# A change to a kernel

A Trainium2 kernel in raw Bass. Each change is traced through the code before it is run; then its result is given, and at the end why.

## The inputs

The reference program's inputs, by name, type and shape:

~~~text
r_dense_features: float32 [2048, 128]
ids: int32 [2048, 26]
tbl_0: float32 [1250, 128]
tbl_1: float32 [12500, 128]
tbl_2: float32 [1250, 128]
tbl_3: float32 [1250, 128]
tbl_4: float32 [125000, 128]
tbl_5: float32 [1250, 128]
tbl_6: float32 [1000, 128]
tbl_7: float32 [1000, 128]
tbl_8: float32 [1250, 128]
tbl_9: float32 [1000, 128]
tbl_10: float32 [12500, 128]
tbl_11: float32 [12500, 128]
tbl_12: float32 [1000, 128]
tbl_13: float32 [1250, 128]
tbl_14: float32 [1000, 128]
tbl_15: float32 [1000, 128]
tbl_16: float32 [1250, 128]
tbl_17: float32 [1000, 128]
tbl_18: float32 [1000, 128]
tbl_19: float32 [1250, 128]
tbl_20: float32 [1000, 128]
tbl_21: float32 [1000, 128]
tbl_22: float32 [12500, 128]
tbl_23: float32 [1250, 128]
tbl_24: float32 [12500, 128]
tbl_25: float32 [12500, 128]
W_top1: float32 [479, 512]
b_top1: float32 [512]
W_top2: float32 [512, 256]
b_top2: float32 [256]
W_top3: float32 [256, 1]
~~~

## The kernel

This version passes the check below. Parts that the changes do not touch are left out, as marked.

~~~python
import concourse.bass as bass
from concourse import mybir
from contextlib import ExitStack
BATCH = 2048
DIM = 128
TABLE_ROWS = [1250, 12500, 1250, 1250, 125000, 1250, 1000, 1000, 1250, 1000, 12500, 12500, 1000,
              1250, 1000, 1000, 1250, 1000, 1000, 1250, 1000, 1000, 12500, 1250, 12500, 12500]
N_TABLES = len(TABLE_ROWS)
FEATURES = N_TABLES + 1
HIDDEN1 = 512
HIDDEN2 = 256
TILE = 128
N_TILES = BATCH // TILE
SLOTS = 2
GROUPS = N_TILES // SLOTS
GCOLS = SLOTS * TILE
LAST = GROUPS - 1
N_ONEHOT = 10
ONEHOTS = [N_ONEHOT] * GROUPS
SMALL = min(TABLE_ROWS)
ONEHOT_TABLES = [f for f in range(N_TABLES) if TABLE_ROWS[f] == SMALL][:N_ONEHOT]
TABLE_ORDER = [f for f in range(N_TABLES) if f not in ONEHOT_TABLES] + ONEHOT_TABLES
N_RESIDENT = min(ONEHOTS)
GATHERED_TABLES = TABLE_ORDER[:N_TABLES - N_RESIDENT]
N_GATHERED = len(GATHERED_TABLES)
SPLIT = 1 + N_TABLES - N_ONEHOT
OH_ROWS = 8
OH_PARTS = SMALL // OH_ROWS
ONEHOT_BUFS = 3
AHEAD = 2
SHARED = ONEHOT_BUFS - 1
LATE_TABLES = 2
N_SPLIT = N_ONEHOT - LATE_TABLES
LOAD_PARTS = 112
PER_BANK = 512 // TILE
BATCHES = [[min(PER_BANK, N_TABLES - x - i) for i in range(0, N_TABLES - x, PER_BANK)] for x in ONEHOTS]
BATCH_SIZES = [size for q in range(GROUPS) for b in range(SLOTS) for size in BATCHES[q]]
EMB_SLOTS = 6
PACK = 4
GMM = TILE // PACK
CHUNK = 8
CHUNKS = GMM // CHUNK
PAIR_G = FEATURES - 1
HALVES = 2
PER_HALF = PACK // HALVES
ROWS = 128 // HALVES
GRAM_M = PER_HALF * PAIR_G
LAST_ROWS = 128 // PACK
GRAM_ROWS = (HALVES - 1) * ROWS + GRAM_M
PER_PAIR = 2
ONEHOTS_AT = [sum(ONEHOTS[:q]) for q in range(GROUPS + 1)]
COPIES_AT = [sum(-(-x // 2) for x in ONEHOTS[:q]) for q in range(GROUPS + 1)]
BATCHES_AT = [SLOTS * sum(len(sizes) for sizes in BATCHES[:q]) for q in range(GROUPS + 1)]
BLOCK = 3
PAIR_KT = 3
BLOCKS = [(0, 0, 0), (12, 0, 78), (24, 0, 120),
          (3, 1, 0), (15, 1, 69), (18, 1, 102),
          (6, 2, 0), (9, 2, 60), (21, 2, 111)]
KT_BLOCKS = [[m for m in BLOCKS if m[1] == kt] for kt in range(PAIR_KT)]
BLOCKS.sort()
KT_ROWS = [127, 126, 126, 128]
BIAS_ROW = 126
# ... lines 63 to 65 left out
N_MOVES = len(BLOCKS)
def block_size(f):
    return min(BLOCK, PAIR_G - f), PAIR_G - f
def pair_row(f, g):
    place = [0] + [t + 1 for t in TABLE_ORDER]
    i, j = sorted((place[f], place[g + 1]))
    return i * (2 * FEATURES - i - 1) // 2 + j - i - 1
def first_table(q):
    return N_ONEHOT - ONEHOTS[q]
def table_of(q, i):
    return (N_SPLIT + i) % N_ONEHOT if q == 0 else first_table(q) + i
def onehot_place(q, i):
    return i % ONEHOT_BUFS if i % ONEHOT_BUFS == SHARED else (i % ONEHOT_BUFS + q) % SHARED
def place_free(q, i):
    if i >= ONEHOT_BUFS:
        return ONEHOTS_AT[q] + i - ONEHOT_BUFS + 1
    if q == 0:
        return 0
    return ONEHOTS_AT[q - 1] + 1 + max(k for k in range(ONEHOTS[q - 1]) if onehot_place(q - 1, k) == onehot_place(q, i))
def early_onehots(q):
    return 1 if q == 2 else 2
def batch_at(q, b, i=0):
    return BATCHES_AT[q] + b * len(BATCHES[q]) + i
def batch_slot(n):
    slot = n % EMB_SLOTS
    return slot, sum(BATCH_SIZES[k] for k in range(slot, n + 1, EMB_SLOTS))
def bank_uses(bank, n):
    return len(range(bank, n, 2))
def batches_after(q, i):
    n = len(BATCHES[q])
    return [k for k in range(n) if max(0, ONEHOTS[q] - 1 - n + k) == i]
def build(nc, dense_t, ids, ids_t, tables, w1, w2, b2, w3, scratch, out):
    fp32 = mybir.dt.float32
    fp32r = mybir.dt.float32r
    i32 = mybir.dt.int32
    ALU = mybir.AluOpType
    ACT = mybir.ActivationFunctionType
# ... lines 103 to 105 left out
    with ctx:
        def sb(name, shape, dt=fp32):
            return ctx.enter_context(nc.sbuf_tensor(name, shape, dt))
        def pb(name, shape):
            return ctx.enter_context(nc.psum_tensor(name, shape, fp32))
        def sem(name):
            return ctx.enter_context(nc.semaphore(name))
        def over(name, shape):
            with nc.sbuf_tensor(name + "_raw", shape, fp32) as raw:
                pass
            return raw, sb(name + "_low", shape, fp32r)
        def under(name, shape):
            return ctx2.enter_context(nc.sbuf_tensor(name, shape, fp32))
        ids_all = sb("ids_all", [128, N_TILES, N_GATHERED], i32)
        ids_by_table = sb("ids_by_table", [128, N_ONEHOT, GCOLS], i32)
        emb = sb("emb", [128, EMB_SLOTS, PER_BANK, DIM])
        featT = sb("featT", [128, SLOTS * GMM * HALVES, FEATURES, PER_HALF])
        gram = sb("gram", [GRAM_ROWS, SLOTS, PER_HALF, PAIR_G, GMM])
        with ExitStack() as ctx2:
            last_gram = under("last_gram", [PAIR_G, PAIR_G, TILE])
        table_high = sb("table_high", [OH_PARTS, N_ONEHOT, OH_ROWS * DIM], fp32r)
        table_raw, table_low = over("table", [OH_PARTS, N_ONEHOT, OH_ROWS * DIM])
        row_id_int = sb("row_id_int", [128, OH_ROWS], i32)
        row_id = sb("row_id", [128, OH_ROWS])
        ident_r = sb("ident_r", [N_ONEHOT, N_ONEHOT], fp32r)
        x1 = sb("x1", [128, KT1, GCOLS])
        with nc.sbuf_tensor("ids_cast", [N_ONEHOT, GCOLS], fp32r) as ids_cast:
            pass
        x1_high = sb("x1_high", [128, KT1, GCOLS], fp32r)
        x1_low = sb("x1_low", [128, KT1, GCOLS], fp32r)
        h2 = sb("h2", [128, M2, GCOLS])
        h2_part = sb("h2_part", [128, GCOLS])
        h2_sum = sb("h2_sum", [128, GCOLS])
        ones = sb("ones", [128, 1])
        y = sb("y", [128, N_TILES])
        w1_high = sb("w1_high", [128, KT1, HIDDEN1], fp32r)
        w1_raw, w1_low = over("w1", [128, KT1, HIDDEN1])
        w2_high = sb("w2_high", [128, M1, HIDDEN2], fp32r)
        w2_raw, w2_low = over("w2", [128, M1, HIDDEN2])
        w3_sb = sb("w3_sb", [128, M2])
        b2_sb = sb("b2_sb", [128, M2])
        ident = sb("ident", [128, 128])
        onehot_own = sb("onehot_own", [128, SHARED, OH_ROWS, GCOLS], fp32r)
        with ExitStack() as ctx3:
            h1_high = ctx3.enter_context(nc.sbuf_tensor("h1_high", [128, M1, GCOLS], fp32r))
            h1_low = ctx3.enter_context(nc.sbuf_tensor("h1_low", [128, M1, GCOLS], fp32r))
        onehot_shared = sb("onehot_shared", [128, OH_ROWS, GCOLS], fp32r)
        onehots = [onehot_own[:, k, :, :] for k in range(SHARED)] + [onehot_shared[:, :, :]]
        ps_t = [pb(f"ps_t{i}", [128, PER_BANK * TILE]) for i in range(2)]
# ... lines 155 to 157 left out
        ps_m = [pb(f"ps_m{i}", [128, 512]) for i in range(2)]
# ... lines 159 to 168 left out
        vectors_loaded = sem("vectors_loaded")
        ident_ready = sem("ident_ready")
        row_ids_made = sem("row_ids_made")
        row_ids_cast = sem("row_ids_cast")
        rows_placed = sem("rows_placed")
        ids_casted = sem("ids_casted")
        ids_spread = sem("ids_spread")
        setup_done = sem("setup_done")
        table_loaded = [sem(f"table_loaded{i}") for i in range(N_ONEHOT)]
        table_high_made = sem("table_high_made")
        table_low_made = sem("table_low_made")
        table_in_bank = [sem(f"table_in_bank{h}") for h in range(2)]
        weights_loaded = [sem(f"weights_loaded{i}") for i in range(2)]
        late_high_made = sem("late_high_made")
        late_low_made = sem("late_low_made")
        onehot_made = sem("onehot_made")
        onehot_used = sem("onehot_used")
        products_copied = sem("products_copied")
        transposed = sem("transposed")
# ... lines 188 to 213 left out
        out_stored = sem("out_stored")
        def features(f, n, b=None):
            pairs = TILE // PER_HALF
            m = slice(0, SLOTS * pairs) if b is None else slice(b * pairs, (b + 1) * pairs)
            return featT[:, m, f:f + n, :].rearrange("d m f i -> d f m i")
        def onehot_rows(q, i, n):
            at = i % PER_PAIR * GCOLS
            return ps_p[(COPIES_AT[q] + i // PER_PAIR) % 2][:, at:at + n * GCOLS]
        def transposed_batch(q, b, i):
            n = batch_at(q, b, i)
            k = BATCH_SIZES[n]
            src = ps_t[n % 2][:, 0:k * TILE]
            return features(1 + i * PER_BANK, k, b), src.rearrange("d (f m i) -> d f m i", f=k, i=PER_HALF)
        def tile_cols(b):
            return slice(b * TILE, (b + 1) * TILE)
        def gram_copy(b, c):
            n = b * CHUNKS + c
            src = ps_g[n % 2][0:GRAM_ROWS, :, 0:GRAM_M].rearrange("p k (g i) -> p i g k", i=PER_HALF)
            return gram[:, b, :, :, c * CHUNK:(c + 1) * CHUNK], src
        def last_gram_copy(c, s):
            at = s * GMM + c * CHUNK
            src = ps_g[c % 2][s * LAST_ROWS:s * LAST_ROWS + PAIR_G, :, 0:PAIR_G]
            return last_gram[:, :, at:at + CHUNK], src.rearrange("f k g -> f g k")
        def stored_block(q, b, j):
            at = b * TILE + j * GMM
            first, i = j // PER_HALF * ROWS, j % PER_HALF
            return scratch[q % 2, :, :, at:at + GMM], gram[first + i:first + GRAM_M:PER_HALF, b, i, :, :]
        def packed_block(q, cols, f, kt, row):
            n, g = block_size(f)
            return x1[row:row + n * g, kt, cols], scratch[q % 2, f:f + n, f:PAIR_G, cols]
        def last_block(f, kt, row):
            n, g = block_size(f)
            return x1[row:row + n * g, kt, tile_cols(1)], last_gram[f:f + n, f:PAIR_G, :]
        def h_bank(m):
            return ps_m[m % 2][:, 0:GCOLS]
# ... lines 249 to 256 left out
        WEIGHT_PARTS = [(0, k, k + 1) for k in range(KT1)] + [(1, k, k + 2) for k in range(0, M1, 2)]
        WEIGHTS_AFTER, WEIGHTS_AHEAD = [3, 5, 7, 9], [3, 5, 8, 9]
        N_LATE = 2 * LATE_TABLES + len(WEIGHT_PARTS)
        def late_table(n):
            table, part = N_SPLIT + n // 2, table_halves[n % 2]
            return (ps_m[1][0:OH_PARTS, :], table_raw[:, table, part], table_high[:, table, part],
                    table_low[:, table, part])
        def late_weights(n):
            w, first, last = WEIGHT_PARTS[n]
            _, raw, high, low = weights[w]
            k = slice(first, last)
            return (ps_m[1][:, :].rearrange("p (k n) -> p k n", k=last - first), raw[:, k, :], high[:, k, :],
                    low[:, k, :])
        def group_ids(q, first, last):
            src = ids_t[q:q + 1, first * GCOLS:last * GCOLS].to_broadcast([128, (last - first) * GCOLS])
            return ids_by_table[:, first:last, :].rearrange("p i s -> p (i s)"), src
        block = ctx.enter_context(nc.Block())
        @block.sync
        def _(sp):
            def load_ids(q, part):
                first, last = ((0, ONEHOT_BUFS), (ONEHOT_BUFS, ONEHOTS[q]))[part]
                at = first_table(q)
                sp.dma_start(*group_ids(q, at + first, at + last)).then_inc(group_ids_loaded[part], 16)
            sp.dma_start(ids_all[:, :, :].rearrange("p t f -> p (t f)"), ids_v).then_inc(ids_loaded, 16)
            for i in range(N_ONEHOT):
                table = table_of(0, i)
                src = tables[ONEHOT_TABLES[table]].rearrange("(p k) d -> p (k d)", k=OH_ROWS)
                for p in (slice(0, LOAD_PARTS), slice(LOAD_PARTS, OH_PARTS)):
                    sp.dma_start(table_raw[p, table, :], src[p, :]).then_inc(table_loaded[table], 16)
            sp.wait_ge(ids_casted, 1)
            load_ids(1, 0)
            for n, (src, raw, _, _) in enumerate(weights):
                sp.dma_start(raw[:, :, :], src).then_inc(weights_loaded[n], 16)
            load_ids(1, 1)
            def store_gram(q, b):
                sp.wait_ge(gram_copied, CHUNKS * (SLOTS * q + b + 1))
                if q > 1:
                    sp.wait_ge(x1_packed, 16 * N_MOVES * (q - 1))
                for j in range(PACK):
                    sp.dma_start(*stored_block(q, b, j)).then_inc(gram_stored[b], 16)
            def pack_x1(q):
                if q > 0:
                    sp.wait_ge(x1_high_made, q)
                    sp.wait_ge(x1_low_made, q)
                for b in range(SLOTS):
                    sp.wait_ge(gram_stored[b], 16 * PACK * (q + 1))
                for move in BLOCKS:
                    sp.dma_start(*packed_block(q, slice(0, GCOLS), *move)).then_inc(x1_packed, 16)
            def load_dense(q):
                sp.wait_ge(dense_copied, q)
                sp.wait_ge(dense_high, q)
                sp.wait_ge(dense_low, q)
                sp.dma_start(x1[:, PAIR_KT, :], dense_t[:, q * GCOLS:(q + 1) * GCOLS]).then_inc(dense_loaded, 16)
            for q in range(LAST):
                if q > 0:
                    sp.wait_ge(onehot_made, ONEHOTS_AT[q] + ONEHOT_BUFS)
                    load_ids(q + 1, 0)
                    sp.wait_ge(onehot_made, ONEHOTS_AT[q + 1])
                    load_ids(q + 1, 1)
                store_gram(q, 0)
                load_dense(q + 1)
                store_gram(q, 1)
                pack_x1(q)
            store_gram(LAST, 0)
            sp.wait_ge(x1_high_made, LAST)
            sp.wait_ge(x1_low_made, LAST)
            sp.wait_ge(gram_stored[0], 16 * PACK * GROUPS)
            for kt in range(PAIR_KT - 1):
                for move in KT_BLOCKS[kt]:
                    sp.dma_start(*packed_block(LAST, tile_cols(0), *move)).then_inc(last_x1_packed[0][kt], 16)
            sp.wait_ge(last_gram_copied[0], CHUNKS)
            sp.wait_ge(last_gram_copied[1], CHUNKS)
            for kt, move in ((0, KT_BLOCKS[0][1]), (0, KT_BLOCKS[0][2]), (1, KT_BLOCKS[1][1]), (2, KT_BLOCKS[2][2])):
                sp.dma_start(*last_block(*move)).then_inc(last_x1_packed[1][kt], 16)
            sp.wait_ge(y_copied, LAST)
            sp.dma_start(out_v, y[:, :]).then_inc(out_stored, 16)
            sp.wait_ge(out_stored, 16)
        @block.gpsimd
        def _(pool):
            pool.memset(ident[:, :], 0.0).then_inc(ident_ready, 1)
            pool.wait_ge(ident_ready, 1)
            pool.affine_select(out=ident[:, :], in_=ident[:, :], compare_op=ALU.not_equal, fill=1.0,
                               base=0, pattern=[[-1, 128]], channel_multiplier=1).then_inc(ident_ready, 1)
            pool.iota(row_id_int[:, :], pattern=[[1, OH_ROWS]], base=0, channel_multiplier=OH_ROWS)\
                .then_inc(row_ids_made, 1)
            pool.wait_ge(ids_loaded, 16)
            for t in range(N_TILES):
                q, b = t // SLOTS, t % SLOTS
                for i, size in enumerate(BATCHES[q]):
                    n = batch_at(q, b, i)
                    slot, _ = batch_slot(n)
                    if n >= EMB_SLOTS:
                        pool.wait_ge(transposed, n - EMB_SLOTS + 1)
                    for k in range(size):
                        f = i * PER_BANK + k
                        pool.indirect_dma_start(
                            out=emb[:, slot, k, :], out_offset=None, in_=tables[GATHERED_TABLES[f]][:, :],
                            in_offset=bass.IndirectOffsetOnAxis(ap=ids_all[:, t, f:f + 1], axis=0),
                        ).then_inc(gathered[slot], 16)
            pool.wait_ge(x1_high_made, LAST)
            pool.wait_ge(x1_low_made, LAST)
            pool.wait_ge(gram_stored[0], 16 * PACK * GROUPS)
            for move in KT_BLOCKS[PAIR_KT - 1]:
                pool.dma_start(*packed_block(LAST, tile_cols(0), *move)).then_inc(last_x1_packed[0][PAIR_KT - 1], 16)
            pool.wait_ge(last_gram_copied[0], CHUNKS)
            pool.wait_ge(last_gram_copied[1], CHUNKS)
            for kt in range(PAIR_KT):
                pool.dma_start(*last_block(*KT_BLOCKS[kt][0])).then_inc(last_x1_pool[kt], 16)
        @block.tensor
        def _(pe):
            def spread_ids(i):
                table = table_of(0, i)
                nc.tensor.matmul(ps_m[i % 2][:, 0:GCOLS], ident_r[:, table:table + 1].to_broadcast([N_ONEHOT, 128]),
                                 ids_cast[:, :], start=True, stop=True).then_inc(ids_spread, 1)
            def onehot_product(q, i):
                table = table_of(q, i)
                n = ONEHOTS_AT[q] + i
                rows = onehots[onehot_place(q, i)][0:OH_PARTS, :, :]
                pair = COPIES_AT[q] + i // PER_PAIR
                if q == 0:
                    if i < LATE_TABLES:
                        pe.wait_ge(table_loaded[table], 32)
                    else:
                        pe.wait_ge(table_high_made, table + 1)
                        pe.wait_ge(table_low_made, 2 * (table + 1))
                if i % PER_PAIR == 0 and pair >= 2:
                    pe.wait_ge(products_copied, pair - 1)
                if q == 1 and table >= N_SPLIT:
                    pe.wait_ge(late_low_made, 2 * (table - N_SPLIT + 1))
                pe.wait_ge(onehot_made, n + 1)
                for k in range(OH_ROWS):
                    dims = slice(k * DIM, (k + 1) * DIM)
                    if q == 0 and i < LATE_TABLES:
                        last = nc.tensor.matmul(onehot_rows(q, i, 1), table_raw[:, table, dims], rows[:, k, :].bitcast(fp32),
                                                start=(k == 0), stop=(k == OH_ROWS - 1))
                        continue
                    for part in (table_high, table_low):
                        last = nc.tensor.matmul(onehot_rows(q, i, 1), part[:, table, dims], rows[:, k, :],
                                                start=(k == 0 and part is table_high),
                                                stop=(k == OH_ROWS - 1 and part is table_low))
                last.then_inc(onehot_used, 1)
                if q == 0 and i + 3 < ONEHOTS[0]:
                    pe.wait_ge(onehot_made, n + 2)
                    spread_ids(i + 3)
            def transpose_batch(q, b, i):
                n = batch_at(q, b, i)
                slot, count = batch_slot(n)
                pe.wait_ge(gathered[slot], 16 * count)
                if n >= 2:
                    pe.wait_ge(bank_copied[n % 2], bank_uses(n % 2, n))
                for k in range(BATCH_SIZES[n]):
                    last = nc.tensor.transpose(ps_t[n % 2][:, k * TILE:(k + 1) * TILE], emb[:, slot, k, :], ident[:, :])
                last.then_inc(transposed, 1)
            def products_and_transposes(q, first=0):
                for i in range(first, ONEHOTS[q]):
                    onehot_product(q, i)
                    for k in batches_after(q, i):
                        transpose_batch(q, 0, k)
            def features_ready(q, b):
                for bank in range(2):
                    pe.wait_ge(bank_copied[bank], bank_uses(bank, batch_at(q, b + 1)))
                if b == 0:
                    pe.wait_ge(dense_copied, q + 1)
                    pe.wait_ge(products_copied, COPIES_AT[q + 1])
            def keep_busy(n):
                for _ in range(n):
                    nc.tensor.matmul(ps_p[1][:, 0:128], ident[:, :], ident[:, :], start=True, stop=True)
            def gram_products(buffer, first):
                for k in range(CHUNK):
                    for h in range(HALVES):
                        m, rows = (first + k) * HALVES + h, slice(h * ROWS, h * ROWS + GRAM_M)
                        last = nc.tensor.matmul(ps_g[buffer][rows, k, 0:GRAM_M],
                                                featT[:, m, 0:PAIR_G, :].rearrange("d f i -> d (f i)"),
                                                featT[:, m, 1:FEATURES, :], start=True, stop=True)
                return last
            def last_gram_products(c):
                for k in range(CHUNK):
                    for j in range(PACK):
                        m, i = (GMM + c * CHUNK + k) * HALVES + j // PER_HALF, j % PER_HALF
                        rows = slice(j * LAST_ROWS, j * LAST_ROWS + PAIR_G)
                        last = nc.tensor.matmul(ps_g[c % 2][rows, k, 0:PAIR_G], featT[:, m, 0:PAIR_G, i],
                                                featT[:, m, 1:FEATURES, i], start=True, stop=True)
                return last
            def gram_chunk(q, b, c):
                n = (SLOTS * q + b) * CHUNKS + c
                if n >= 2:
                    pe.wait_ge(gram_copied, n - 1)
                gram_products(n % 2, b * GMM + c * CHUNK).then_inc(gram_made, 1)
            def last_gram_chunk(c):
                if c >= 2:
                    pe.wait_ge(last_gram_copied[0], c - 1)
                    pe.wait_ge(last_gram_copied[1], c - 1)
                else:
                    pe.wait_ge(gram_copied, SLOTS * CHUNKS * LAST + CHUNKS + c - 1)
                last_gram_products(c).then_inc(gram_made, 1)
            def split_products(out, w_high, w_low, x_high, x_low, first, final):
                nc.tensor.matmul(out, w_high, x_high, start=first, stop=False)
                nc.tensor.matmul(out, w_high, x_low, start=False, stop=False)
                return nc.tensor.matmul(out, w_low, x_high, start=False, stop=final)
            def x1_ready(u):
                pe.wait_ge(x1_high_made, u + 1)
                pe.wait_ge(x1_low_made, u + 1)
                pe.wait_ge(dense_high, u + 1)
                pe.wait_ge(dense_low, u + 1)
                if u == 0:
                    pe.wait_ge(late_low_made, N_LATE)
# ... lines 463 to 473 left out
            def layer1_and_transposes(q):
                for m in range(M1):
                    layer1(q - 1, m)
                    if m >= M1 - 2:
                        transpose_batch(q, 1, m)
            def layer2(u):
                def products(m, kts):
                    w = slice(m * 128, (m + 1) * 128)
                    for kt in kts:
                        last = split_products(h_bank(m), w2_high[:, kt, w], w2_low[:, kt, w],
                                              h1_high[:, kt, :], h1_low[:, kt, :], kt == 0, kt == M1 - 1)
                    return last
# ... lines 486 to 491 left out
            def layer3(u):
                pe.wait_ge(h2_summed, u + 1)
                for b in range(SLOTS):
                    last = nc.tensor.matmul(ps_y[:, b:b + 1], h2_sum[:, tile_cols(b)], ones[:, :], start=True, stop=True)
                last.then_inc(y_made, 1)
            def last_layer1(kt):
                n = KT_ROWS[kt]
                for m in range(M1):
                    if kt == PAIR_KT and m >= 2:
                        pe.wait_ge(h2_copied, M2 * (LAST - 1) + m - 1)
                    w = slice(m * 128, (m + 1) * 128)
                    last = split_products(last_h1_banks[m], w1_high[0:n, kt, w], w1_low[0:n, kt, w],
                                          x1_high[0:n, kt, :], x1_low[0:n, kt, :], kt == PAIR_KT, kt == PAIR_KT - 1)
                    if kt == PAIR_KT - 1:
                        last.then_inc(last_h1_made, 1)
# ... lines 507 to 516 left out
            def last_layer3(kt):
                for b in range(SLOTS):
                    last = nc.tensor.matmul(last_y_banks[b][:, 1:2], h2[:, kt, tile_cols(b)], w3_sb[:, kt:kt + 1],
                                            start=(kt == 0), stop=(kt == M2 - 1))
                return last
            def first_tile(q):
                products_and_transposes(q, AHEAD if q == 1 else 0)
                if q > 1:
                    layer3(q - 2)
                transpose_batch(q, 1, 0)
                features_ready(q, 0)
                for c in range(CHUNKS):
                    gram_chunk(q, 0, c)
                transpose_batch(q, 1, 1)
            pe.wait_ge(ids_casted, 1)
            pe.wait_ge(setup_done, 3)
            for i in range(2):
                spread_ids(i)
            pe.wait_ge(ident_ready, 2)
            keep_busy(6)
            pe.wait_ge(onehot_made, 1)
            spread_ids(2)
            first_tile(0)
            transpose_batch(0, 1, 2)
            onehot_product(1, 0)
            transpose_batch(0, 1, 3)
            for i in range(1, AHEAD):
                onehot_product(1, i)
# ... lines 545 to 561 left out
            layer2(LAST - 1)
            pe.wait_ge(dense_high, GROUPS)
            pe.wait_ge(dense_low, GROUPS)
            last_layer1(PAIR_KT)
            for kt in range(PAIR_KT):
# ... lines 567 to 581 left out
        def _(dve):
            def make_onehot(q, i):
                if q == 0:
                    dve.wait_ge(ids_spread, i + 1)
                    ids_at, rows_at = ps_m[i % 2][:, 0:GCOLS], row_id[:, :]
                else:
                    dve.wait_ge(group_ids_loaded[0 if i < ONEHOT_BUFS else 1], 16 * q)
                    dve.wait_ge(rows_placed, 1)
                    ids_at, rows_at = ids_by_table[:, table_of(q, i), :], ps_rows
                if place_free(q, i) > 0:
                    dve.wait_ge(onehot_used, place_free(q, i))
                if early_onehots(q) <= i < ONEHOT_BUFS and q > 1:
                    dve.wait_ge(h2_copied, M2 * (q - 2) + 1)
                    dve.wait_ge(h2_made, M2 * (q - 1))
                shape = [128, OH_ROWS, GCOLS]
                nc.vector.tensor_tensor(
                    onehots[onehot_place(q, i)], ids_at.unsqueeze(1).to_broadcast(shape),
                    rows_at.unsqueeze(2).to_broadcast(shape), ALU.is_equal).then_inc(onehot_made, 1)
            def make_onehots(q, first, last):
                for i in range(first, last):
                    make_onehot(q, i)
            def copy_transposes(q, i):
                n = batch_at(q, 1, i)
                dve.wait_ge(transposed, n + 1)
                nc.vector.tensor_copy(*transposed_batch(q, 1, i)).then_inc(bank_copied[n % 2], 1)
            def copy_last_gram(c):
                dve.wait_ge(gram_made, SLOTS * CHUNKS * LAST + CHUNKS + c + 1)
                for s in range(PACK // 2, PACK):
                    last = nc.vector.tensor_copy(*last_gram_copy(c, s))
                last.then_inc(last_gram_copied[1], 1)
            def split_x1(q):
                dve.wait_ge(x1_high_made, q + 1)
                at = slice(0, 128), slice(0, PAIR_KT)
                nc.vector.tensor_sub(x1_low[at], x1[at], x1_high[at].bitcast(fp32)).then_inc(x1_low_made, 1)
            def split_dense(q):
                dve.wait_ge(dense_high, q + 1)
                nc.vector.tensor_sub(x1_low[:, PAIR_KT, :], x1[:, PAIR_KT, :],
                                     x1_high[:, PAIR_KT, :].bitcast(fp32)).then_inc(dense_low, 1)
            def split_h1(u, m):
                dve.wait_ge(h1_high_made, M1 * u + m + 1)
                nc.vector.scalar_tensor_tensor(
                    h1_low[:, m, :], h_bank(m), 0.0, h1_high[:, m, :].bitcast(fp32),
                    op0=ALU.max, op1=ALU.subtract).then_inc(h1_low_made, 1)
            def split_last_x1(n, cols, kts):
                dve.wait_ge(last_x1_high, n + 1)
                nc.vector.tensor_sub(x1_low[:, kts, cols], x1[:, kts, cols],
                                     x1_high[:, kts, cols].bitcast(fp32)).then_inc(last_x1_low, 1)
            def sum_h2(u):
                dve.wait_ge(h2_scaled, u + 1)
                dve.wait_ge(y_made, u)
                nc.vector.scalar_tensor_tensor(h2_sum[:, :], h2[:, 1, :], w3_sb[:, 1:2], h2_part[:, :],
                                               op0=ALU.mult, op1=ALU.add).then_inc(h2_summed, 1)
            def split_late_table(n):
                dve.wait_ge(late_high_made, n + 1)
                bank, _, high, low = late_table(n)
                nc.vector.tensor_sub(low, bank, high.bitcast(fp32)).then_inc(late_low_made, 1)
            def split_weights(n):
                dve.wait_ge(late_high_made, 2 * LATE_TABLES + n + 1)
                bank, _, high, low = late_weights(n)
                nc.vector.tensor_sub(low, bank, high.bitcast(fp32)).then_inc(late_low_made, 1)
            def split_table(i):
                for h, part in enumerate(table_halves):
                    dve.wait_ge(table_in_bank[h], i + 1)
                    nc.vector.tensor_sub(table_low[:, i, part], table_banks[h],
                                         table_high[:, i, part].bitcast(fp32)).then_inc(table_low_made, 1)
            dve.wait_ge(row_ids_made, 1)
            nc.vector.tensor_copy(row_id[:, :], row_id_int[:, :]).then_inc(row_ids_cast, 1)
            nc.vector.memset(x1[96:128, 0:PAIR_KT, :], 1.0).then_inc(setup_done, 1)
            nc.vector.memset(ones[:, :], 1.0).then_inc(setup_done, 1)
            dve.wait_ge(ident_ready, 2)
            nc.vector.tensor_copy(ident_r[:, :], ident[0:N_ONEHOT, 0:N_ONEHOT]).then_inc(setup_done, 1)
            dve.wait_ge(first_ids_loaded, 16)
            nc.vector.tensor_copy(ids_cast[:, :], ids_by_table[0:N_ONEHOT, 0, :]).then_inc(ids_casted, 1)
            dve.wait_ge(row_ids_cast, 1)
            make_onehots(0, 0, ONEHOT_BUFS + 1)
            for i in range(N_SPLIT):
                split_table(i)
                if ONEHOT_BUFS + 1 + i < N_ONEHOT:
                    make_onehot(0, ONEHOT_BUFS + 1 + i)
            nc.vector.tensor_copy(ps_rows, row_id_int[:, :]).then_inc(rows_placed, 1)
            make_onehot(1, 0)
            split_late_table(0)
            make_onehot(1, 1)
            copy_transposes(0, 0)
            split_late_table(1)
# ... lines 667 to 701 left out
            split_dense(LAST)
            dve.wait_ge(onehot_used, ONEHOTS_AT[GROUPS])
            for c in range(CHUNKS):
                copy_last_gram(c)
            dve.wait_ge(vectors_loaded, 32)
            for m in range(M2):
                dve.wait_ge(h2_made, M2 * (LAST - 1) + m + 1)
                nc.vector.tensor_scalar(h2[:, m, :], h_bank(m), b2_sb[:, m:m + 1], 0.0, op0=ALU.add, op1=ALU.max)\
                    .then_inc(h2_copied, 1)
            dve.wait_ge(h2_copied, M2 * LAST)
            nc.vector.tensor_scalar(h2_part[:, :], h2[:, 0, :], w3_sb[:, 0:1], None, op0=ALU.mult)\
                .then_inc(h2_scaled, 1)
# ... lines 714 to 717 left out
            for m in range(M1):
                dve.wait_ge(last_h1_high, m + 1)
                nc.vector.scalar_tensor_tensor(
                    h1_low[:, m, :], last_h1_banks[m], 0.0, h1_high[:, m, :].bitcast(fp32),
                    op0=ALU.max, op1=ALU.subtract).then_inc(last_h1_low, 1)
            dve.wait_ge(y_made, LAST)
            dve.wait_ge(last_h2_made, 2)
            nc.vector.tensor_scalar(h2[:, 1, :], last_h2_banks[1], b2_sb[:, 1:2], 0.0, op0=ALU.add, op1=ALU.max)\
                .then_inc(last_h2_copied[1], 1)
        @block.scalar
        def _(act):
            act.dma_start(ids_by_table[0:N_ONEHOT, 0, :], ids_t[0:1, :].rearrange("o (i s) -> (o i) s", i=N_ONEHOT))\
                .then_inc(first_ids_loaded, 16)
            act.dma_start(x1[:, PAIR_KT, :], dense_t[:, 0:GCOLS]).then_inc(dense_loaded, 16)
            with nc.allow_non_contiguous_dma(reason="512 values, once"):
                act.dma_start(b2_sb[:, :], b2.rearrange("(m p) -> p m", p=128)).then_inc(vectors_loaded, 16)
                act.dma_start(w3_sb[:, :], w3.rearrange("(m p) o -> p (m o)", p=128)).then_inc(vectors_loaded, 16)
            def split_table(i):
                act.wait_ge(table_loaded[i], 32)
                nc.scalar.activation(table_high[:, i, :], table_raw[:, i, :], ACT.Copy)\
                    .then_inc(table_high_made, 1)
                for h, part in enumerate(table_halves):
                    if i > 0:
                        act.wait_ge(table_low_made, 2 * (i - 1) + h + 1)
                    nc.scalar.activation(table_banks[h], table_raw[:, i, part], ACT.Copy)\
                        .then_inc(table_in_bank[h], 1)
            def copy_products(q, j):
                n = min(2, ONEHOTS[q] - 2 * j)
                act.wait_ge(onehot_used, ONEHOTS_AT[q] + 2 * j + n)
                nc.scalar.activation(
                    features(SPLIT + table_of(q, 2 * j), n),
                    onehot_rows(q, 2 * j, n).rearrange("d (f m i) -> d f m i", f=n, i=PER_HALF),
                    ACT.Copy).then_inc(products_copied, 1)
            def copy_transposes(q, i):
                n = batch_at(q, 0, i)
                act.wait_ge(transposed, n + 1)
                nc.scalar.activation(*transposed_batch(q, 0, i), ACT.Copy).then_inc(bank_copied[n % 2], 1)
            def split_late(n, bank, raw, high, _):
                if n == 0:
                    act.wait_ge(onehot_made, ONEHOTS[0])
                else:
                    act.wait_ge(late_low_made, n)
                nc.scalar.activation(bank, raw, ACT.Copy)
                nc.scalar.activation(high, raw, ACT.Copy).then_inc(late_high_made, 1)
            def split_late_table(n):
                act.wait_ge(onehot_used, n // 2 + 1)
                split_late(n, *late_table(n))
            def split_weights(n):
                act.wait_ge(weights_loaded[WEIGHT_PARTS[n][0]], 16)
                split_late(2 * LATE_TABLES + n, *late_weights(n))
            def copy_first_half(q):
                act.wait_ge(dense_loaded, 16 * (q + 1))
                for h in range(HALVES):
                    src = x1[:, PAIR_KT, :].rearrange("d (b h i k) -> d b h i k", b=SLOTS, h=HALVES, i=PER_HALF)
                    last = nc.scalar.activation(
                        featT[:, h::HALVES, 0, :].rearrange("d (b k) i -> d b k i", b=SLOTS),
                        src[:, :, h, :, :].rearrange("d b i k -> d b k i"), ACT.Copy)
                last.then_inc(dense_copied, 1)
                for i in range(ONEHOTS[q]):
                    if q == 0 and i < N_SPLIT:
                        split_table(i)
                    if i % 2 == 1 or i == ONEHOTS[q] - 1:
                        copy_products(q, i // 2)
                    for k in batches_after(q, i):
                        copy_transposes(q, k)
                    if q == 0 and i == N_SPLIT - 1:
                        split_late_table(0)
                    if q == 1 and i in WEIGHTS_AHEAD:
                        split_weights(2 + WEIGHTS_AHEAD.index(i))
                if q == 0:
                    split_late_table(1)
            def copy_gram(q, b, c):
                act.wait_ge(gram_made, CHUNKS * (SLOTS * q + b) + c + 1)
                if c == 0 and q > 0:
                    act.wait_ge(gram_stored[b], 16 * PACK * q)
                dst, src = gram_copy(b, c)
                nc.scalar.activation(dst, src, ACT.Copy).then_inc(gram_copied, 1)
            def copy_last_gram(c):
                act.wait_ge(gram_made, SLOTS * CHUNKS * LAST + CHUNKS + c + 1)
                for s in range(PACK // 2):
                    last = nc.scalar.activation(*last_gram_copy(c, s), ACT.Copy)
                last.then_inc(last_gram_copied[0], 1)
            def split_x1(q):
                act.wait_ge(x1_packed, 16 * N_MOVES * (q + 1))
                at = slice(0, 128), slice(0, PAIR_KT)
                nc.scalar.activation(x1_high[at], x1[at], ACT.Copy).then_inc(x1_high_made, 1)
            def split_dense():
                nc.scalar.activation(x1_high[:, PAIR_KT, :], x1[:, PAIR_KT, :], ACT.Copy).then_inc(dense_high, 1)
            def split_last_x1(b, cols, kts):
                for kt in kts:
                    if b == 0:
                        act.wait_ge(last_x1_packed[0][kt], 16 * len(KT_BLOCKS[kt]))
                    else:
                        act.wait_ge(last_x1_packed[1][kt], 16 * (len(KT_BLOCKS[kt]) - 1))
                        act.wait_ge(last_x1_pool[kt], 16)
                at = slice(0, 128), slice(kts[0], kts[-1] + 1), cols
                nc.scalar.activation(x1_high[at], x1[at], ACT.Copy).then_inc(last_x1_high, 1)
            def relu1(u, blocks=range(M1)):
                for m in blocks:
                    act.wait_ge(h1_made, M1 * u + m + 1)
                    nc.scalar.activation(h1_high[:, m, :], h_bank(m), ACT.Relu).then_inc(h1_high_made, 1)
            def relu2(u):
                act.wait_ge(h2_summed, u)
                for m in range(M2):
                    act.wait_ge(h2_made, M2 * u + m + 1)
                    nc.scalar.activation(h2[:, m, :], h_bank(m), ACT.Relu, bias=b2_sb[:, m:m + 1])\
                        .then_inc(h2_copied, 1)
                act.wait_ge(h2_copied, M2 * (u + 1))
                nc.scalar.activation(h2_part[:, :], h2[:, 0, :], ACT.Copy, scale=w3_sb[:, 0:1]).then_inc(h2_scaled, 1)
            def copy_scores(u):
                act.wait_ge(y_made, u + 1)
                nc.scalar.activation(y[:, SLOTS * u:SLOTS * (u + 1)], ps_y, ACT.Copy).then_inc(y_copied, 1)
            for q in range(GROUPS):
                copy_first_half(q)
# ... lines 832 to 853 left out
                if q == 0:
                    split_weights(1)
            act.wait_ge(onehot_used, ONEHOTS_AT[GROUPS])
            for c in range(CHUNKS):
                copy_last_gram(c)
# ... lines 859 to 872 left out
            nc.scalar.activation(h2[:, 0, :], last_h2_banks[0], ACT.Relu, bias=b2_sb[:, 0:1])\
                .then_inc(last_h2_copied[0], 1)
            act.wait_ge(y_made, GROUPS)
            nc.scalar.activation(y[:, SLOTS * (LAST - 1):].rearrange("p (u b) -> p u b", u=2), last_y, ACT.Copy)\
                .then_inc(y_copied, 1)
def w1_rows(a, b1, np):
    rows = np.zeros((KT1, 128, HIDDEN1), a.dtype)
    for f0, kt, row in BLOCKS:
        n, g = block_size(f0)
        for f in range(f0, f0 + n):
            for k in range(f, PAIR_G):
                rows[kt, row + (f - f0) * g + k - f0] = a[pair_row(f, k)]
    rows[0, BIAS_ROW] = b1
    rows[PAIR_KT] = a[FEATURES * (FEATURES - 1) // 2:]
    return rows.reshape(KT1 * 128, HIDDEN1)
def kernel(**inputs):
    import numpy as _np
    import concourse.bacc as _bacc
    from concourse import mybir as _mybir
    from concourse.bass_utils import run_bass_kernel_spmd as _run
    nc = _bacc.Bacc("TRN2", target_bir_lowering=False, num_devices=1)
    by_tile = _np.asarray(inputs["r_dense_features"]).reshape(TILE, N_TILES, DIM).transpose(2, 1, 0)
    inputs["dense_t"] = by_tile.reshape(DIM, BATCH)
    in_packs = _np.arange(TILE).reshape(PACK, GMM).T.reshape(TILE)
    inputs["ids"] = _np.asarray(inputs["ids"]).reshape(TILE, N_TILES, N_TABLES)[in_packs].reshape(BATCH, N_TABLES)
    by_table = inputs["ids"].reshape(TILE, GROUPS, SLOTS, N_TABLES).transpose(3, 1, 2, 0)
    inputs["ids_t"] = by_table[ONEHOT_TABLES].transpose(1, 0, 2, 3).reshape(GROUPS, N_ONEHOT * GCOLS)
    names = ["dense_t", "ids", "ids_t"] + [f"tbl_{f}" for f in range(N_TABLES)]
    names += ["W_top1", "W_top2", "b_top2", "W_top3"]
    arrays, args = {}, {}
    for name in names:
        a = inputs[name]
        if name == "ids":
            a = a[:, GATHERED_TABLES]
        if name == "W_top1":
            a = w1_rows(_np.asarray(a), _np.asarray(inputs["b_top1"]), _np)
        a = _np.ascontiguousarray(a)
        arrays[f"in_{name}_dram"] = a
        args[name] = nc.dram_tensor(f"in_{name}_dram", a.shape, _mybir.dt.from_np(a.dtype), kind="ExternalInput").ap()
    out = nc.dram_tensor("out_0_dram", (BATCH, 1), _mybir.dt.float32, kind="ExternalOutput").ap()
    scratch = nc.dram_tensor("gram_dram", (2, PAIR_G, PAIR_G, GCOLS), _mybir.dt.float32, kind="Internal").ap()
# ... lines 914 to 918 left out
~~~

## The check

Each version is built for the chip and then run in the instruction-level simulator with its race detector on. The run must end, and the outputs must be finite and agree with the reference within bounds. A version can fail by a data race, a semaphore race, a deadlock, NaN or inf, wrong values, a read of memory that it has not written, or a refusal by the build. The simulator fills memory that was never written with NaN and refuses most reads of bytes that still belong to an earlier tile. The race detector takes semaphore waits and drains, with what follows from them, as order. Queue order serves between TensorE's matmuls and transposes, except in the row-tile case below; on another engine it does not order a compute instruction's write after an earlier compute instruction's read, whatever the distance. It also counts as data races, when nothing orders them, two engines on one PSUM bank and 32-partition quadrant, reads included; two matmuls from different row tiles of one tiling mode into one bank and quadrant; and two Pool instructions in which different Q7 cores both read or both write the same 16 partitions, the cores being counted from each operand's start partition. A wait on an engine's compute instruction covers its earlier compute instructions. Most reads of SBUF or PSUM bytes last written under another tensor's name are refused, padding included.

## Change 1, to the kernel above

~~~diff
--- before.py
+++ after.py
@@ -19,21 +19,25 @@
 ONEHOTS = [N_ONEHOT] * GROUPS
 SMALL = min(TABLE_ROWS)
 ONEHOT_TABLES = [f for f in range(N_TABLES) if TABLE_ROWS[f] == SMALL][:N_ONEHOT]
-TABLE_ORDER = [f for f in range(N_TABLES) if f not in ONEHOT_TABLES] + ONEHOT_TABLES
+FIRST_TABLE = 23
+FIRST_ROWS = 2
+TABLE_ORDER = [f for f in range(N_TABLES) if f not in ONEHOT_TABLES + [FIRST_TABLE]] + [FIRST_TABLE] + ONEHOT_TABLES
 N_RESIDENT = min(ONEHOTS)
 GATHERED_TABLES = TABLE_ORDER[:N_TABLES - N_RESIDENT]
 N_GATHERED = len(GATHERED_TABLES)
+GATHERED = [N_GATHERED - (1 if q == 0 else 0) for q in range(GROUPS)]
 SPLIT = 1 + N_TABLES - N_ONEHOT
 OH_ROWS = 8
 OH_PARTS = SMALL // OH_ROWS
 ONEHOT_BUFS = 3
 AHEAD = 2
+FIRST_AFTER = 5
 SHARED = ONEHOT_BUFS - 1
 LATE_TABLES = 2
 N_SPLIT = N_ONEHOT - LATE_TABLES
 LOAD_PARTS = 112
 PER_BANK = 512 // TILE
-BATCHES = [[min(PER_BANK, N_TABLES - x - i) for i in range(0, N_TABLES - x, PER_BANK)] for x in ONEHOTS]
+BATCHES = [[min(PER_BANK, n - i) for i in range(0, n, PER_BANK)] for n in GATHERED]
 BATCH_SIZES = [size for q in range(GROUPS) for b in range(SLOTS) for size in BATCHES[q]]
 EMB_SLOTS = 6
 PACK = 4
@@ -120,6 +124,11 @@
         ids_by_table = sb("ids_by_table", [128, N_ONEHOT, GCOLS], i32)
         emb = sb("emb", [128, EMB_SLOTS, PER_BANK, DIM])
         featT = sb("featT", [128, SLOTS * GMM * HALVES, FEATURES, PER_HALF])
+        with ExitStack() as ctx1:
+            def first(name, shape):
+                return ctx1.enter_context(nc.sbuf_tensor(name, shape, fp32))
+            first_raw = first("first_raw", [OH_PARTS, (OH_ROWS + FIRST_ROWS) * DIM])
+            first_onehot_end = first("first_onehot_end", [128, FIRST_ROWS, GCOLS])
         gram = sb("gram", [GRAM_ROWS, SLOTS, PER_HALF, PAIR_G, GMM])
         with ExitStack() as ctx2:
             last_gram = under("last_gram", [PAIR_G, PAIR_G, TILE])
@@ -127,9 +136,13 @@
         table_raw, table_low = over("table", [OH_PARTS, N_ONEHOT, OH_ROWS * DIM])
         row_id_int = sb("row_id_int", [128, OH_ROWS], i32)
         row_id = sb("row_id", [128, OH_ROWS])
-        ident_r = sb("ident_r", [N_ONEHOT, N_ONEHOT], fp32r)
+        first_id_int = sb("first_id_int", [128, FIRST_ROWS], i32)
+        first_id = sb("first_id", [128, FIRST_ROWS])
+        ident_r = sb("ident_r", [N_ONEHOT + 1, N_ONEHOT + 1], fp32r)
         x1 = sb("x1", [128, KT1, GCOLS])
-        with nc.sbuf_tensor("ids_cast", [N_ONEHOT, GCOLS], fp32r) as ids_cast:
+        with nc.sbuf_tensor("ids_cast", [N_ONEHOT + 1, GCOLS], fp32r) as ids_cast:
+            pass
+        with nc.sbuf_tensor("first_onehot", [128, OH_ROWS, GCOLS], fp32) as first_onehot:
             pass
         x1_high = sb("x1_high", [128, KT1, GCOLS], fp32r)
         x1_low = sb("x1_low", [128, KT1, GCOLS], fp32r)
@@ -175,6 +188,11 @@
         ids_spread = sem("ids_spread")
         setup_done = sem("setup_done")
         table_loaded = [sem(f"table_loaded{i}") for i in range(N_ONEHOT)]
+        first_table_loaded = sem("first_table_loaded")
+        first_ids_spread = sem("first_ids_spread")
+        first_onehot_made = sem("first_onehot_made")
+        first_used = sem("first_used")
+        first_copied = sem("first_copied")
         table_high_made = sem("table_high_made")
         table_low_made = sem("table_low_made")
         table_in_bank = [sem(f"table_in_bank{h}") for h in range(2)]
@@ -267,6 +285,8 @@
             k = slice(first, last)
             return (ps_m[1][:, :].rearrange("p (k n) -> p k n", k=last - first), raw[:, k, :], high[:, k, :],
                     low[:, k, :])
+        first_parts = [(slice(0, OH_ROWS * DIM), slice(0, SMALL), OH_ROWS),
+                       (slice(OH_ROWS * DIM, (OH_ROWS + FIRST_ROWS) * DIM), slice(SMALL, TABLE_ROWS[FIRST_TABLE]), FIRST_ROWS)]
         def group_ids(q, first, last):
             src = ids_t[q:q + 1, first * GCOLS:last * GCOLS].to_broadcast([128, (last - first) * GCOLS])
             return ids_by_table[:, first:last, :].rearrange("p i s -> p (i s)"), src
@@ -279,6 +299,11 @@
                 sp.dma_start(*group_ids(q, at + first, at + last)).then_inc(group_ids_loaded[part], 16)
             sp.dma_start(ids_all[:, :, :].rearrange("p t f -> p (t f)"), ids_v).then_inc(ids_loaded, 16)
             for i in range(N_ONEHOT):
+                if i == FIRST_AFTER:
+                    for part, rows, unit in first_parts:
+                        src = tables[FIRST_TABLE][rows, :].rearrange("(p k) d -> p (k d)", k=unit)
+                        for p in (slice(0, LOAD_PARTS), slice(LOAD_PARTS, OH_PARTS)):
+                            sp.dma_start(first_raw[p, part], src[p, :]).then_inc(first_table_loaded, 16)
                 table = table_of(0, i)
                 src = tables[ONEHOT_TABLES[table]].rearrange("(p k) d -> p (k d)", k=OH_ROWS)
                 for p in (slice(0, LOAD_PARTS), slice(LOAD_PARTS, OH_PARTS)):
@@ -339,6 +364,8 @@
                                base=0, pattern=[[-1, 128]], channel_multiplier=1).then_inc(ident_ready, 1)
             pool.iota(row_id_int[:, :], pattern=[[1, OH_ROWS]], base=0, channel_multiplier=OH_ROWS)\
                 .then_inc(row_ids_made, 1)
+            pool.iota(first_id_int[:, :], pattern=[[1, FIRST_ROWS]], base=SMALL, channel_multiplier=FIRST_ROWS)\
+                .then_inc(row_ids_made, 1)
             pool.wait_ge(ids_loaded, 16)
             for t in range(N_TILES):
                 q, b = t // SLOTS, t % SLOTS
@@ -366,8 +393,20 @@
         def _(pe):
             def spread_ids(i):
                 table = table_of(0, i)
-                nc.tensor.matmul(ps_m[i % 2][:, 0:GCOLS], ident_r[:, table:table + 1].to_broadcast([N_ONEHOT, 128]),
+                nc.tensor.matmul(ps_m[i % 2][:, 0:GCOLS], ident_r[:, table:table + 1].to_broadcast([N_ONEHOT + 1, 128]),
                                  ids_cast[:, :], start=True, stop=True).then_inc(ids_spread, 1)
+            def spread_first_ids():
+                nc.tensor.matmul(ps_t[0][:, 0:GCOLS], ident_r[:, N_ONEHOT:].to_broadcast([N_ONEHOT + 1, 128]),
+                                 ids_cast[:, :], start=True, stop=True).then_inc(first_ids_spread, 1)
+            def first_table_product():
+                pe.wait_ge(first_table_loaded, 64)
+                pe.wait_ge(first_onehot_made, 2)
+                n = OH_ROWS + FIRST_ROWS
+                for k in range(n):
+                    rows = first_onehot[0:OH_PARTS, k, :] if k < OH_ROWS else first_onehot_end[0:OH_PARTS, k - OH_ROWS, :]
+                    last = nc.tensor.matmul(ps_t[1][:, 0:GCOLS], first_raw[:, k * DIM:(k + 1) * DIM], rows,
+                                            start=(k == 0), stop=(k == n - 1))
+                last.then_inc(first_used, 1)
             def onehot_product(q, i):
                 table = table_of(q, i)
                 n = ONEHOTS_AT[q] + i
@@ -402,6 +441,10 @@
                 n = batch_at(q, b, i)
                 slot, count = batch_slot(n)
                 pe.wait_ge(gathered[slot], 16 * count)
+                if n == 0:
+                    pe.wait_ge(first_onehot_made, 2)
+                if n == 1:
+                    pe.wait_ge(first_copied, 1)
                 if n >= 2:
                     pe.wait_ge(bank_copied[n % 2], bank_uses(n % 2, n))
                 for k in range(BATCH_SIZES[n]):
@@ -410,6 +453,8 @@
             def products_and_transposes(q, first=0):
                 for i in range(first, ONEHOTS[q]):
                     onehot_product(q, i)
+                    if q == 0 and i == FIRST_AFTER - 1:
+                        first_table_product()
                     for k in batches_after(q, i):
                         transpose_batch(q, 0, k)
             def features_ready(q, b):
@@ -532,6 +577,7 @@
             pe.wait_ge(setup_done, 3)
             for i in range(2):
                 spread_ids(i)
+            spread_first_ids()
             pe.wait_ge(ident_ready, 2)
             keep_busy(6)
             pe.wait_ge(onehot_made, 1)
@@ -646,14 +692,23 @@
                                          table_high[:, i, part].bitcast(fp32)).then_inc(table_low_made, 1)
             dve.wait_ge(row_ids_made, 1)
             nc.vector.tensor_copy(row_id[:, :], row_id_int[:, :]).then_inc(row_ids_cast, 1)
+            dve.wait_ge(row_ids_made, 2)
+            nc.vector.tensor_copy(first_id[:, :], first_id_int[:, :]).then_inc(row_ids_cast, 1)
             nc.vector.memset(x1[96:128, 0:PAIR_KT, :], 1.0).then_inc(setup_done, 1)
             nc.vector.memset(ones[:, :], 1.0).then_inc(setup_done, 1)
             dve.wait_ge(ident_ready, 2)
-            nc.vector.tensor_copy(ident_r[:, :], ident[0:N_ONEHOT, 0:N_ONEHOT]).then_inc(setup_done, 1)
+            nc.vector.tensor_copy(ident_r[:, :], ident[0:N_ONEHOT + 1, 0:N_ONEHOT + 1]).then_inc(setup_done, 1)
             dve.wait_ge(first_ids_loaded, 16)
-            nc.vector.tensor_copy(ids_cast[:, :], ids_by_table[0:N_ONEHOT, 0, :]).then_inc(ids_casted, 1)
-            dve.wait_ge(row_ids_cast, 1)
-            make_onehots(0, 0, ONEHOT_BUFS + 1)
+            nc.vector.tensor_copy(ids_cast[:, :], ids_by_table[0:N_ONEHOT + 1, 0, :]).then_inc(ids_casted, 1)
+            dve.wait_ge(row_ids_cast, 2)
+            make_onehots(0, 0, ONEHOT_BUFS)
+            dve.wait_ge(first_ids_spread, 1)
+            for place, rows_at in ((first_onehot, row_id), (first_onehot_end, first_id)):
+                shape = [128, rows_at.shape[1], GCOLS]
+                nc.vector.tensor_tensor(
+                    place[:, :, :], ps_t[0][:, 0:GCOLS].unsqueeze(1).to_broadcast(shape),
+                    rows_at[:, :].unsqueeze(2).to_broadcast(shape), ALU.is_equal).then_inc(first_onehot_made, 1)
+            make_onehot(0, ONEHOT_BUFS)
             for i in range(N_SPLIT):
                 split_table(i)
                 if ONEHOT_BUFS + 1 + i < N_ONEHOT:
@@ -726,7 +781,8 @@
                 .then_inc(last_h2_copied[1], 1)
         @block.scalar
         def _(act):
-            act.dma_start(ids_by_table[0:N_ONEHOT, 0, :], ids_t[0:1, :].rearrange("o (i s) -> (o i) s", i=N_ONEHOT))\
+            act.dma_start(ids_by_table[0:N_ONEHOT + 1, 0, :],
+                          ids_t[0:1, :].rearrange("o (i s) -> (o i) s", i=N_ONEHOT + 1))\
                 .then_inc(first_ids_loaded, 16)
             act.dma_start(x1[:, PAIR_KT, :], dense_t[:, 0:GCOLS]).then_inc(dense_loaded, 16)
             with nc.allow_non_contiguous_dma(reason="512 values, once"):
@@ -776,6 +832,11 @@
                 for i in range(ONEHOTS[q]):
                     if q == 0 and i < N_SPLIT:
                         split_table(i)
+                    if q == 0 and i == FIRST_AFTER:
+                        act.wait_ge(first_used, 1)
+                        nc.scalar.activation(features(SPLIT - 1, 1),
+                                             ps_t[1][:, 0:GCOLS].rearrange("d (f m i) -> d f m i", f=1, i=PER_HALF),
+                                             ACT.Copy).then_inc(first_copied, 1)
                     if i % 2 == 1 or i == ONEHOTS[q] - 1:
                         copy_products(q, i // 2)
                     for k in batches_after(q, i):
@@ -896,7 +957,7 @@
     in_packs = _np.arange(TILE).reshape(PACK, GMM).T.reshape(TILE)
     inputs["ids"] = _np.asarray(inputs["ids"]).reshape(TILE, N_TILES, N_TABLES)[in_packs].reshape(BATCH, N_TABLES)
     by_table = inputs["ids"].reshape(TILE, GROUPS, SLOTS, N_TABLES).transpose(3, 1, 2, 0)
-    inputs["ids_t"] = by_table[ONEHOT_TABLES].transpose(1, 0, 2, 3).reshape(GROUPS, N_ONEHOT * GCOLS)
+    inputs["ids_t"] = by_table[ONEHOT_TABLES + [FIRST_TABLE]].transpose(1, 0, 2, 3).reshape(GROUPS, -1)
     names = ["dense_t", "ids", "ids_t"] + [f"tbl_{f}" for f in range(N_TABLES)]
     names += ["W_top1", "W_top2", "b_top2", "W_top3"]
     arrays, args = {}, {}
~~~

### Trace

1. The hunks in order.
 - Constants: `FIRST_TABLE = 23`, `FIRST_ROWS = 2`, a new `TABLE_ORDER`, `GATHERED`, `FIRST_AFTER = 5`, `BATCHES`.
 - SBUF: `first_raw` and `first_onehot_end` under `gram`; `first_id_int`, `first_id`; `ident_r` and `ids_cast` grow to 11; `first_onehot` is a second block opened and closed after `ids_cast`.
 - Five semaphores; `first_parts`.
 - SP: four loads of table 23. Pool: a second iota.
 - PE: `spread_first_ids` into `ps_t[0]`, `first_table_product` into `ps_t[1]`, two waits in `transpose_batch`, and the calls.
 - DVE: a cast of `first_id`, wider copies, two compares into `first_onehot` and `first_onehot_end`.
 - ACT: an 11-row id load; a copy from `ps_t[1]`.
 - Host: `ids_t` gets 11 tables.

2. Do the constants agree? `TABLE_ROWS[23]` is 1250, SMALL is 1000, OH_PARTS is 125. The first part has 1000 = 125 × 8 rows, the second 250 = 125 × 2. N_GATHERED stays 16 and index 15 is table 23. For q = 0 the batches are [4, 4, 4, 3]; for later q, [4, 4, 4, 4]. There are still four per tile, so the batch counts stand. `features(SPLIT - 1, 1)` names feature 16 = 1 + 15, the one the short batch leaves. `pair_row` uses the same `TABLE_ORDER`. These agree.

3. Are the new row ids right? The first iota gives 8p + k and the second `base=SMALL, channel_multiplier=FIRST_ROWS`, so 1000 + 2p + k. The loads put row 8p + k, and 1000 + 2p + k, on partition p. Partitions 125 to 127 of the compares are not read by the product, which takes `0:OH_PARTS`. The cast waits `row_ids_made` 2, and the compares come after `row_ids_cast` 2. The values match the loaded layout.

4. Id load and spreading: `ids_t` row 0 holds 11 × 256 values, rearranged to 11 rows. `ident_r` is 11 by 11, and column 10 picks row 10. `group_ids` slices only up to table 10 of the row, still legal. The 11 rows of `ids_by_table[.., 0, :]` are cast before `ids_casted`, for which SP waits ahead of `load_ids(1, 0)`. Closed by that wait.

5. Banks. `spread_first_ids` writes `ps_t[0]`; DVE waits `first_ids_spread` 1, reads it twice, raising `first_onehot_made` to 2; `transpose_batch` for n = 0 waits for 2 before writing that bank. `ps_t[1]` is written by the product, read by ACT after `first_used`, and batch 1 waits `first_copied` 1. No printed access to either bank is left unordered.

6. Can these waits form a cycle? `batches_after(0, i)` gives batch 0 after i = 5, batch 1 after i = 6. The new product follows i = 4. ACT copies at i = 5, before `copy_products(0, 2)`, which PE feeds without needing that copy first. `first_table_loaded` reaches 64 from four loads queued before the sixth one-hot table. DVE waits `first_ids_spread`, which PE issues before any product. No cycle shows.

7. `first_raw` is 10 × 128 × 4 = 5120 B and `first_onehot_end` 2048 B, 7168 in all, under `gram` of 2 × 2 × 26 × 32 × 4 = 13312 B. The first write of `gram` waits `gram_made`, and the new product is earlier on PE, whose matmuls complete in program order by the Trainium skill's account of TensorE. Closed.

8. Where does `first_onehot` lie? `ids_cast` is opened after `x1` and closed by `pass`; `first_onehot` is then opened with nothing allocated between, and closed too; then `x1_high`. The helper `over` relies on the same reuse: a closed block's start goes to the next tensor. So `ids_cast` (11 partitions, bytes 0 to 1023) and `first_onehot` (128 partitions, bytes 0 to 8191) begin at one address. `first_onehot[0:11, 0, :]` covers all of `ids_cast`. Is `ids_cast` dead when DVE writes it?

9. Its readers are `spread_first_ids` and `spread_ids(i)`. PE issues spreads 0 and 1, the first-id spread, and 2 before the products. The rest come from `if q == 0 and i + 3 < ONEHOTS[0]: pe.wait_ge(onehot_made, n + 2); spread_ids(i + 3)`, so spread 3 follows product 0, and spread 9 follows product 6. Seven reads of `ids_cast` remain.

10. DVE runs `make_onehots(0, 0, ONEHOT_BUFS)`, the third waiting `ids_spread` 3, then waits `first_ids_spread` 1, then writes `first_onehot`. Those waits cover PE through spread 2 only. Nothing makes DVE wait for `ids_spread` 4 until `make_onehot(0, 3)`, which stands after both new compares.

11. Does PE wait for DVE instead? Spread 3 waits `onehot_made` 2, the second one-hot; spread 4 waits 3, the third. The new compares come after the third and increment only `first_onehot_made`, for which PE first waits after product 4. So the write of `first_onehot` and the reads by spreads 3 and 4 have no order in either direction. It is a write by DVE against a read by PE on partitions 0 to 10, with no semaphore path between.

12. What of the later reads? Spread 5 follows product 2 and waits `onehot_made` 4, made by `make_onehot(0, 3)`, behind the compares on DVE. That read is ordered after the write, and finds bytes written under the name `first_onehot`: zeros and ones instead of ids. It would be refused, on every schedule, if the run reached it.

13. Which is met earlier? On PE, spreads 3 and 4 precede spread 5, and the compare precedes the increment that spread 5 waits for. Thus the unordered pair has taken place before spread 5 may start. The pair is unordered whatever the timing. If spread 3 or 4 happens to run late, the refusal for a foreign name could show at that read instead.

14. Remaining places. `x1_high` and `x1_low` later cover the same bytes; their dense splits are called partly in left-out lines of the kernel, so no claim is made there. The operands of the new matmuls are fp32 with fp32, into 256 columns of one bank, which is legal. The space added outside the overlays is small.

15. Weighing: the arithmetic, banks and waits for the new table hold, but `first_onehot` is laid over `ids_cast` while seven spreads still have to read it. The race with spreads 3 and 4 is present on every schedule and comes before the certain refused read of spread 5. The forecast is a data race, with a refused read as the next likeliest report.

Verdict before the run: it fails with a data race (chance of passing: 3 in 100).

### Result

The version read memory that it had not written, or went out of bounds.

~~~text
RuntimeError: Attempt to read data for sbuf tensor ids_cast (id: 23) accessed memory that's potentially conflicting with
  - first_onehot (line 145, 
~~~

## Trying a fix

Steps 8 to 12 found this. The message names `ids_cast` (id 23) as read and `first_onehot` (line 145, then cut) as the conflict. A repair must keep `ids_cast` bytes 0 to 1023 clear; nesting the second block does so without extra waits.

~~~diff
--- before.py
+++ after.py
@@ -142,7 +142,6 @@
         x1 = sb("x1", [128, KT1, GCOLS])
         with nc.sbuf_tensor("ids_cast", [N_ONEHOT + 1, GCOLS], fp32r) as ids_cast:
-            pass
-        with nc.sbuf_tensor("first_onehot", [128, OH_ROWS, GCOLS], fp32) as first_onehot:
-            pass
+            with nc.sbuf_tensor("first_onehot", [128, OH_ROWS, GCOLS], fp32) as first_onehot:
+                pass
         x1_high = sb("x1_high", [128, KT1, GCOLS], fp32r)
         x1_low = sb("x1_low", [128, KT1, GCOLS], fp32r)
~~~

`first_onehot` now takes bytes 1024 to 9215 after `x1`, so the compares no longer touch `ids_cast`. It reaches 1024 bytes into `h2`, behind `x1_high` and `x1_low`. The first write of `h2` likely follows layer 2, long after `first_table_product` on PE, and ACT passes `first_used` at i = 5. No later block moves, so the space total stands. The risk left is a hidden fault in left-out lines, such as an early user of those bytes. Chance of passing: 88 in 100.

The patched version passed the check.

The run confirms that the nested block ends the refusal and that the kernel then passes; the patched version was not run on a chip. The patch cures the fault: the compares no longer write `ids_cast`, no wait is added, and every part of the change stays. It gives up only the shared start of the two blocks. The forecast guessed at left-out lines for the first write of `h2`; the pass fits that guess. The reach of 1024 bytes into `h2` also rests on a left-out line: it takes `KT1` to be 4, the number of entries in `KT_ROWS`. The "must" of the try is too strong: bytes 0 to 1023 need to stay clear only until spread 9 has read them.

## Why change 1 failed

The deciding rule is in the stated check: most reads of bytes last written under another tensor's name are refused. Spread 5 always comes after the overwrite. Spreads 3 and 4 are unordered with it and would be refused too if they ran late; the message names no instruction.

Before the change `ids_cast` lay over `x1_high` alone, and no DVE compare wrote there.

A chip would compute wrong values too (not run): spread 5 and later would broadcast zeros and ones as ids, so the one-hots would be wrong.

The trace in hindsight. Steps 8 to 12 reached the cause, and step 13 holds as well. The error that decided the forecast is in step 15.

Step 13 is right that "the unordered pair has taken place before spread 5 may start". Step 15 turns this into a forecast, because the race "comes before the certain refused read of spread 5". That assumed, without support, that a missing order is reported before a read stops the run. Step 12 had already shown a refused read that is certain if the run gets so far. The race remains real by the printed waits, but this run's message does not show it.

Step 14 is also inexact: it calls the operands of the new matmuls fp32, but `spread_first_ids` multiplies `ident_r` and `ids_cast`, which are both fp32r. This had no part in the result. No step named a second fault apart from this overlay, and none showed: in the patched version `first_onehot` starts behind `ids_cast`, so the race of spreads 3 and 4 is gone with the refusal.

To carry over. When a scratch tensor is laid over another closed tensor, list every read that still needs the older one's values on the shared bytes, and find the wait, or other order that the check accepts, that puts the overwrite after all of them. Where a read can run after the overwrite, weigh its refusal as well as a race on the same bytes.
